# A change to a kernel

A Trainium2 kernel in raw Bass. Each change is traced through the code before it is run; then its result is given, and at the end why.

## The kernel

This version passes the check below. Parts that the changes do not touch are left out, as marked.

~~~python
from contextlib import ExitStack
import numpy as np
import concourse.bass as bass
from concourse import mybir
F32 = mybir.dt.float32
U32 = mybir.dt.uint32
ALU = mybir.AluOpType
ACT = mybir.ActivationFunctionType
AX = mybir.AxisListType
P = 128
EPS = 1e-5
class Attention:
    def __init__(self, index, heads_per_step, keys, remainder_width, scale, bodies):
        self.index = index
# ... lines 15 to 25 left out
def flamingo(nc, t_in, out):
    B, S, D = t_in["x"].shape
    T = B * S
    NT = T // P
    DK = D // P
    _, NKEY, DC = t_in["ctx_768"].shape
    CK = DC // 2
    KEYS = B * NKEY
    INNER = t_in["L0_xattn_Wq"].shape[1]
    NC = INNER // P
# ... lines 36 to 42 left out
                   [(0, 1, True, 0, 0, 0), (1, 5, False, 0, 0, 0), (5, 6, True, 0, 0, 0), (6, 7, True, 0, 0, 0),
                    (7, 8, True, 0, 0, 0)])
# ... lines 45 to 51 stand in the diff
        sems = {}
        def sem(name):
            if name not in sems:
                sems[name] = ctx.enter_context(nc.semaphore(name))
            return sems[name]
        banks = ctx.enter_context(nc.psum_tensor("banks", [P, 8, 512], F32))
        x = sb("x", [P, NT, D])
        ident = sb("ident", [P, P])
        gates = sb("gates", [P, 4])
# ... lines 61 to 64 left out
        zero_eps = sb("zero_eps", [P, 2])
# ... lines 66 to 70 left out
        gated_bo = sb("gated_bo", [P, D])
        ctxT = sb("ctxT", [CK, 2, KEYS])
        ctx_rem1 = sb("ctx_rem1", [CK, 2, P])
        BLK = 4 * P
        NB = T // BLK
        CYCLES = 3
        ones = sb("ones", [P, P])
        before = sb("before", [P, P])
# ... lines 79 to 91 left out
        V = reg_a.part(2 * NC * 3 * P, "p (b c i n) -> p b c i n", b=2, c=NC, i=3)
# ... lines 93 to 108 left out
        twist = reg_a.part(4 * D * NB, "p (t d) -> p t d", d=D)
# ... lines 110 to 134 left out
        def late(n, pattern="p n -> p n", rows=P, **dims):
            view = w1_region[0:rows, at[0]:at[0] + n]
            at[0] += n
            return view.rearrange(pattern, **dims) if dims else view
        cur = late(NT * D, "p (t d) -> p t d", t=NT)
# ... lines 140 to 145 left out
        gw2, gw3 = late(64), late(1, rows=64)
        gb1, gb2, gb3 = late(1), late(1, rows=64), late(1)
        reach = late(1)
        gw3_wide = late(P, rows=64)
        mean_sb = late(4, "p (k b) -> p k b", k=DK)
        g1, g2, g3 = late(2), late(2, rows=64), late(2)
        half_b4, half_gb3 = late(1), late(1)
# ... lines 153 to 158 stand in the diff
        y_pair = late(4 * D, "p (r i d) -> p r i d", r=2, i=2)
        coef = late(NT * 4, "p (t q) -> p t q", t=NT)
# ... lines 161 to 164 left out
        top_at = sb("top_at", [P, NT, 8], U32)
# ... lines 166 to 174 left out
        slot_now = sb("slot_now", [P, 2, TOP], U32)
# ... lines 176 to 179 left out
        tiles_base = sb("tiles_base", [P, E])
        iota_e = sb("iota_e", [P, E])
# ... lines 182 to 188 stand in the diff
        owner = sb("owner", [1, SLOTS], mybir.dt.int32)
        xn_rows = nc.dram_tensor("xn_rows", [T, D], F32, kind="Internal").ap()
        y_slots = nc.dram_tensor("y_slots", [SLOTS * P, D], F32, kind="Internal").ap()
# ... lines 192 to 204 left out
        def finals(eng, *names_counts):
            for name, count in names_counts:
                eng.wait_ge(sem(name), count)
        def load_keys_values(eng, layer):
            for w, dst, name in (("Wk", Wk, "wk_in"), ("Wv", Wv, "wv_in")):
                src = t_in[f"L{layer}_xattn_{w}"].rearrange("(k p) n -> p k n", p=CK)
                eng.dma_start(dst, src).then_inc(sem(name), 16)
        def load_attention(eng, layer):
            n = f"L{layer}_xattn_"
            eng.dma_start(Wq[:], t_in[n + "Wq"].rearrange("(k p) n -> p k n", p=P)).then_inc(sem("wq_in"), 16)
            wo, bo = ("Wo", "bo") if layer == 0 else ("Wout", "bout")
            eng.dma_start(Wo[:], t_in[n + wo].rearrange("(k p) n -> p k n", p=P)).then_inc(sem("wo_in"), 16)
            eng.dma_start(gated_bo[:], t_in[n + bo].partition_broadcast(P)).then_inc(sem("bo_in"), 16)
# ... lines 218 to 229 left out
        def pe_kv(pe, L, kinds):
            base = KV0 * L.index
            pe.wait_ge(sem("wk_in"), 16 * (L.index + 1))
            for n, (kind, a, half) in enumerate(kv_units(L)):
                if kind not in kinds:
                    continue
                if n == NC:
                    pe.wait_ge(sem("wv_in"), 16 * (L.index + 1))
                    pe.wait_ge(sem("rem_ready"), 2)
                if n >= (4 if n < NC else NC + 3):
                    pe.wait_ge(sem("kv_sb"), base + n - (3 if n < NC else 2))
                bank = kv_bank(n)
                for k in range(2):
                    if kind == "k":
                        o, l, r = bank[:, 0:KEYS], Wk[:, k, a * P:(a + 1) * P], ctxT[:, k, :]
                    else:
                        r = Wv[:, k, half * 512:(half + 1) * 512]
                        start = a * (NKEY if L.index == 0 else P)
                        l = ctxT[:, k, start:start + P] if kind == "v" else (
                            ctx_rem[:, k, a, :] if L.index == 0 else ctx_rem1[:, k, :])
# ... lines 250 to 259 stand in the diff
                if kind == "k" and L.index == 0:
                    for i in range(2):
                        rows = slice(64 * i, 64 * i + 64)
                        last = dve.tensor_scalar_mul(K0[rows, :, a, i * NKEY:(i + 1) * NKEY],
                                                     bank[rows, 0:KEYS].rearrange("p (b n) -> p b n", b=2), L.scale)
                elif kind == "k":
                    last = dve.tensor_scalar(K1[:, a, 0:KEYS], bank[:, 0:KEYS], L.scale, 0.0, ALU.mult, ALU.add,
                                             accum_out=kmean[:, a:a + 1])
                elif kind == "v" and L.index == 0:
                    for i in range(2):
                        last = dve.tensor_copy(
                            V[:, a, half * 4:half * 4 + 4, i, i * 64:(i + 1) * 64],
                            bank.rearrange("p (c i n) -> p c i n", c=4, i=2)[:, :, i, :])
                elif kind == "v":
                    last = dve.tensor_copy(V[:, 0, half * 4:half * 4 + 4, a, :],
                                           bank.rearrange("p (c n) -> p c n", c=4))
                else:
                    for j in range(L.hs):
                        rows = slice(L.rw * j, L.rw * (j + 1))
                        blk = (2 * j) // L.hs
                        col = (j * L.dh) % P
                        for g in range(2):
                            last = dve.tensor_copy(
                                V[rows, a, half * 4 + 2 * g + blk, 2, col:col + L.dh],
                                bank[rows, (g * L.hs + j) * L.dh:(g * L.hs + j + 1) * L.dh])
                last.then_inc(sem("kv_sb"), 1)
# ... lines 286 to 311 left out
        def pe_pv(pe, g, b):
            for u in range(2):
                for i in range(3):
                    m = 2 * u + i if i < 2 else 4
                    mm = pe.matmul(o_ps[:, u * P:(u + 1) * P], V[:, b, 2 * g + u, i, :],
                                   probsT[:, g % 2, m * P:(m + 1) * P], start=(i == 0), stop=(i == 2))
            mm.then_inc(sem("o_ps"), 1)
        def pe_out(pe, r):
            for c in range(NC):
                mm = pe.matmul(misc_ps[:, 0:D], oT[:, r, c, :], Wo[:, c, :], start=(c == 0), stop=(c == NC - 1))
# ... lines 322 to 328 stand in the diff
            pe.wait_ge(sem("xt_sb"), t0 + 1)
            pe_q(pe, 0, 0)
            pe.wait_ge(sem("q_sb"), 2 * t0 + 1)
            pe_q(pe, 0, 1)
            pe.wait_ge(sem("kv_sb"), KV0 * L.index + NC)
# ... lines 334 to 340 stand in the diff
                    t = 2 * i + r
                    t_first, t_last = first and r == 0, last and r == 1
# ... lines 343 to 412 left out
        def pool_rstd(pool, t, n, which, count, slot=None):
            at = slice(t, t + n) if isinstance(t, int) else bass.ds(t, n)
            source = mean_var[:, at] if slot is None else moments[:, slot:slot + 1]
# ... lines 416 to 428 left out
        def dve_normalize(dve, t):
            dve.tensor_scalar(xn[:], tile_of(x, t), column_of(mean_var[:, :, 0], t), column_of(rstd, t),
                              ALU.subtract, ALU.mult).then_inc(sem("xn_ready"), 1)
        def mix(dve, t, r, c):
            if c == 0:
                dve.wait_ge(sem(f"gathered{r}"), 32 * (t // 2 + 1) if isinstance(t, int) else (t - r) * 16 + 32)
# ... lines 435 to 437 left out
            dve.scalar_tensor_tensor(tile_of(x, t), y_pair[:, r, c, :], column_of(w, t), tile_of(x, t),
                                     ALU.mult, ALU.add).then_inc(sem("mixed" if c else "mixed_first"), 1)
        def dve_attention(dve, L):
            t0, s0 = NT * L.index, STEPS * L.index
            if L.index == 0:
# ... lines 443 to 447 left out
                dve.wait_ge(sem("kv_zero"), 1)
            else:
                dve.wait_ge(sem("kv_zero"), 2)
            dve_kv(dve, L, "k")
            if L.index == 1:
# ... lines 453 to 458 stand in the diff
                for t in range(4):
                    aggregate(dve, t, "in", NT + 4, t == 3)
            if L.index == 1:
                dve.wait_ge(sem("kv_sb"), KV0 + NC)
# ... lines 463 to 473 left out
            def row_max(g, s):
# ... lines 475 to 485 left out
                                  ALU.subtract).then_inc(sem("shifted_done"), 1)
# ... lines 487 to 493 stand in the diff
                dve.wait_ge(sem("pt_ps"), s0 + s + 1)
# ... lines 495 to 499 left out
            def add_y(t, r):
                dve.wait_ge(sem("y_ps"), t0 + t + 1)
                dve.wait_ge(sem("xb_ready"), t0 + t + 1)
                dve.scalar_tensor_tensor(tile_of(x, t), misc_ps[:, 0:D], gates[:, L.index:L.index + 1],
                                         x_biased[:, r, :], ALU.mult, ALU.add).then_inc(sem("y_done"), 1)
            def emit(i, first, last, before, batch, after):
                for r in range(2):
                    t = 2 * i + r
                    t_first, t_last = first and r == 0, last and r == 1
                    for g in range(4):
# ... lines 510 to 531 left out
                        if g == 1 and not last:
                            dve.wait_ge(sem("xt_ps"), t0 + t + 2)
                            if L.index == 1:
                                dve.wait_ge(sem("rstd_in"), max(3, t + 2) if isinstance(t, int) else t + 2)
# ... lines 536 to 561 left out
        def act_attention(act, L):
            t0, s0 = NT * L.index, STEPS * L.index
            def evacuate_xT(t, r):
                act.wait_ge(sem("xt_ps"), t0 + t + 1)
                act.copy(xT[:, r], misc_ps[:, 0:D].rearrange("p (k n) -> p k n", k=DK)).then_inc(sem("xt_sb"), 1)
# ... lines 567 to 569 left out
            def evacuate_q(t, r, half):
                act.wait_ge(sem("q_ps"), 2 * (t0 + t) + half + 1)
# ... lines 572 to 587 left out
            def emit(i, first, last, before, batch, after):
                for r in range(2):
                    t = 2 * i + r
                    t_first, t_last = first and r == 0, last and r == 1
                    for g in range(4):
                        s = 4 * t + g
                        if not (t_last and g == 3):
                            if not (t_first and g == 0):
                                act.wait_ge(sem("p_norm"), s0 + s)
                            exponentials((g + 1) % 4, s + 1)
                        if not (t_first and g == 0):
                            evacuate_probsT(s - 1, (g - 1) % 2)
                        if not t_last:
                            if g == 0:
                                evacuate_xT(t + 1, 1 - r)
                            if g == 1:
                                evacuate_q(t + 1, 1 - r, 0)
                            if g == 2:
                                evacuate_q(t + 1, 1 - r, 1)
            bodies(act, L, emit)
            evacuate_probsT(STEPS - 1, 1)
        def slots_now(pool, t, r, reused):
# ... lines 610 to 613 left out
            if reused is not None:
                pool.wait_ge(sem("mixed"), reused if not isinstance(reused, int) else t - 1)
# ... lines 616 to 621 left out
        def pool_attention(pool, L):
            t0, s0 = NT * L.index, STEPS * L.index
            def emit(i, first, last, before, batch, after):
                for r in range(2):
                    t = 2 * i + r
                    for g in range(4):
                        s = 4 * t + g
                        pool.wait_ge(sem("recip_ready"), s0 + s + 1)
                        gathering = L.index == 1 and (not isinstance(t, int) or t + 5 < NT)
                        if g == 1 and gathering:
                            pool.wait_ge(sem("slot_now_ready"), t + 6)
                        if not (first and r == 0 and g < 2):
                            pool.wait_ge(sem("pt_ps"), s0 + s - 1)
                        pr = probs[:, g % 2, :].rearrange("p (j n) -> p j n", j=L.hs)
                        whole = normed[:, g % 2, 0:512].rearrange("p (j n) -> p j n", j=L.hs)
                        rest = normed[:, g % 2, 512:640].rearrange("p (j n) -> p j n", j=L.hs)
                        rc = recip[:, g % 2, 0:L.hs].unsqueeze(2)
                        split = L.chunks * P
                        pool.tensor_tensor(whole, pr[:, :, 0:split], rc.broadcast_to([P, L.hs, split]), ALU.mult)
                        pool.tensor_tensor(rest, pr[:, :, split:L.width], rc.broadcast_to([P, L.hs, L.rw]),
                                           ALU.mult).then_inc(sem("p_norm"), 1)
                        if L.index == 1 and g == 0 and (not isinstance(t, int) or 1 <= t <= NT - 4):
                            pool_rstd(pool, t + 3, 1, "in", t + 3, slot=3 - r)
                        if g == 0 and gathering:
                            slots_now(pool, t + 5, 1 - r, t + 4)
                        if g == 1 and gathering:
                            gather(pool, t + 5, 1 - r)
                        if g == 3 and not first:
                            pool_rstd(pool, t - 2, 1, "out", OUT * L.index + t - 1, slot=r)
                        if g == 2:
                            pool.wait_ge(sem("xn_ready"), t0 + t + 1)
                            if not first:
                                pool.wait_ge(sem("y_done"), t0 + t - 1)
                            pool.tensor_tensor(x_biased[:, r, :], tile_of(x, t), gated_bo[:],
                                               ALU.add).then_inc(sem("xb_ready"), 1)
            if L.index == 0:
# ... lines 658 to 660 left out
                pool.wait_ge(sem("bo_in"), 16)
                pool.tensor_tensor(gated_bo[:], gated_bo[:], gates[:, 0:1].broadcast_to([P, D]), ALU.mult)\
                    .then_inc(sem("gbo_ready"), 1)
                pool_rstd(pool, 4, NT - 4, "in", 2)
# ... lines 665 to 670 stand in the diff
            pe.wait_ge(sem("wr_in"), 32)
            pe.wait_ge(sem("y_done"), NT)
# ... lines 673 to 698 left out
        def dve_routing(dve):
# ... lines 700 to 705 left out
            for t in range(NT):
                dve.tensor_scalar(xn_all[:, t, :], x[:, t, :], mean_var[:, t, 0:1], rstd[:, t:t + 1],
                                  ALU.subtract, ALU.mult).then_inc(sem("xe_ready"), 1)
# ... lines 709 to 711 left out
            for t in range(NT):
                last = dve.max(top[:, t, :], logits[:, t, :])
            link(last)
            for t in range(NT):
                last = dve.max_index(top_at[:, t, :], top[:, t, :], logits[:, t, :])
# ... lines 717 to 719 left out
            for c in range(TOP):
                last = dve.tensor_tensor(chosen[:, c], iota_e[:].unsqueeze(1).broadcast_to([P, NT, E]),
                                         top_atf[:, :, c].unsqueeze(2).broadcast_to([P, NT, E]), ALU.is_equal)
            link(last)
            dve.tensor_tensor(either[:], chosen[:, 0], chosen[:, 1], ALU.add).then_inc(sem("either_ready"), 1)
            dve.wait_ge(sem("rank_ps"), 1)
            link(dve.tensor_copy(totals[:], banks[:, 5, 0:NT * E].rearrange("p (t e) -> p t e", t=NT)))
            for e in range(E):
                last = dve.tensor_tensor_scan(upto[:, :, e], ones[:, 0:NT], totals[:, :, e], 0.0, ALU.mult, ALU.add)
# ... lines 729 to 751 left out
            for c in range(TOP):
                n = slice(c * NT, (c + 1) * NT)
                last = dve.tensor_tensor(numbered[:, n], in_tile[:, n],
                                         token_id.unsqueeze(2).broadcast_to([P, NT, SLOTS]), ALU.mult)
            last.then_inc(sem("numbered_ready"), 1)
            for n in range(0, TOP * NT, 8):
                dve.tensor_tensor(in_row[:, n:n + 8], iota_row.unsqueeze(1).broadcast_to([P, 8, P]),
# ... lines 759 to 765 stand in the diff
            link(dve.tensor_scalar_mul(weight[:, 2, :], weight[:, 0, :], gates[:, 2:3]))
            dve.tensor_tensor(weight[:, 3, :], weight[:, 1, :], weight[:, 2, :], ALU.mult).then_inc(sem("weight_ready"), 1)
        def act_routing(act):
            for t in range(NT):
                act.wait_ge(sem("xet_ps"), t + 1)
                if t >= 4:
                    act.wait_ge(sem("logit_ps"), t - 3)
                act.copy(xeT[:, t % 4], banks[:, t % 4, 0:D].rearrange("p (k n) -> p k n", k=DK)).then_inc(sem("xet_sb"), 1)
# ... lines 774 to 783 stand in the diff
        def sp_experts(sp):
            ys = y_slots.rearrange("(j p) d -> p j d", p=P)
# ... lines 786 to 794 stand in the diff
        def pe_experts(pe):
            pe.wait_ge(sem("w1_in"), 16)
            pe.wait_ge(sem("owner_ready"), 1)
            pe.wait_ge(sem("token_ready"), 1)
# ... lines 799 to 803 left out
            def hidden(e, r, part):
                for k in range(DK):
                    w = W1[:, bass.ds(e, 1), k, part * H:(part + 1) * H].rearrange("p a n -> p (a n)")
                    mm = pe.matmul(banks[:, 2 * r + part, :], xgT[:, r, k, :], w, start=(k == 0), stop=(k == DK - 1))
# ... lines 808 to 810 left out
            turn_x(1, 0, 1)
            e = owner_of(pe, 0)
# ... lines 813 to 822 stand in the diff
                        if not (first and r == 0):
                            pe.wait_ge(sem("a_read"), j)
                        hidden(e_next, 1 - r, 0)
                    pe.wait_ge(sem("act_ready"), j + 1)
                    if not first:
                        pe.wait_ge(sem("at_sb"), j - 1)
                    for k in range(HK):
                        mm = pe.transpose(banks[:, 4 + r, k * P:(k + 1) * P], a_act[:, r, k * P:(k + 1) * P], ident[:])
                    mm.then_inc(sem("at_ps"), 1)
                    if not final:
# ... lines 833 to 839 stand in the diff
                    if not (first and r == 0):
                        pe.wait_ge(sem("ey_sb"), j)
                    for k in range(HK):
                        w = W2[:, bass.ds(e, 1), k, :].rearrange("p a n -> p (a n)")
                        mm = pe.matmul(o_ps[:, 0:D], actT[:, r, k, :], w, start=(k == 0), stop=(k == HK - 1))
                    mm.then_inc(sem("ey_ps"), 1)
            slot_bodies(pe, emit)
        def act_experts(act):
            def evacuate_x(j, r):
                act.wait_ge(sem("xgt_ps"), j + 1)
                act.copy(xgT[:, r], misc_ps[:, 0:D].rearrange("p (k n) -> p k n", k=DK)).then_inc(sem("xgt_sb"), 1)
            def silu(j, r):
                act.wait_ge(sem("a_read"), j + 1)
                act.activation(a_act[:, r, :], a_act[:, r, :], ACT.Silu).then_inc(sem("silu_done"), 1)
# ... lines 854 to 869 stand in the diff
            dve.wait_ge(sem("owner_ready"), 1)
            dve.wait_ge(sem("b12_in"), 32)
            def inputs(j, r, wait_free):
                e = owner_of(dve, j)
                for part, buf, ps, read in ((0, a_act, "ha_ps", "a_read"), (1, g_act, "hg_ps", "g_read")):
# ... lines 875 to 879 left out
                            dve.wait_ge(sem("act_ready"), j - 1)
                    dve.tensor_tensor(buf[:, r, :], banks[:, 2 * r + part, :],
# ... lines 882 to 891 stand in the diff
                    if not first:
                        dve.wait_ge(sem(f"ey_out{r}"), 16 * i)
                    dve.tensor_tensor(y_slot[:, r], o_ps[:, 0:D], b2[:, bass.ds(e, 1), :].rearrange("p a n -> p (a n)"),
                                      ALU.add).then_inc(sem("ey_sb"), 1)
            slot_bodies(dve, emit)
        def pool_experts(pool):
            def tokens_now(j, r):
                pool.tensor_copy(token_now[:, r:r + 1], column_of(token_of, j)).then_inc(sem("token_now_ready"), 1)
# ... lines 900 to 903 left out
            pool.wait_ge(sem("token_ready"), 1)
# ... lines 905 to 907 left out
            for j in range(2):
                pool.wait_ge(sem("token_now_ready"), j + 1)
# ... lines 910 to 926 stand in the diff
        def load_coupling(eng):
            n = "L1_ffn_"
            def ld(dst, src):
                eng.dma_start(dst, src).then_inc(sem("coupling_in"), 16)
# ... lines 931 to 939 left out
            for dst, src in ((cb2, "cn_b2"), (cb3, "cn_b3"), (gb1, "gc_b1"), (gb2, "gc_b2")):
                ld(dst, t_in[n + src].unsqueeze(1))
            for dst, src in ((cb4, "cn_b4"), (gb3, "gc_b3"), (reach, "adaptive_range")):
                ld(dst, t_in[n + src].partition_broadcast(P))
        LOADS = 16
        ORDER = [("turn", 0), ("turn", 1), ("l1", 0), ("turn", 2), ("l1", 1), ("turn", 3), ("l2", 0), ("l1", 2),
                 ("l2", 1), ("l3", 0), ("l1", 3), ("l2", 2), ("l3", 1), ("l4", 0), ("l2", 3), ("l3", 2), ("l4", 1),
# ... lines 947 to 958 stand in the diff
                    for k in range(DK):
                        for t in range(4):
                            mm = pe.transpose(banks[:, 2 * j + k, t * P:(t + 1) * P],
                                              cur[:, 4 * j + t, k * P:(k + 1) * P], ident[:])
                    mm.then_inc(sem("turn_ps"), 1)
                elif kind == "l1":
                    pe.wait_ge(sem("turn_sb"), NB * c + j + 1)
# ... lines 966 to 970 left out
                elif kind == "l2":
                    pe.wait_ge(sem("l1_sb"), NB * c + j + 1)
# ... lines 973 to 975 left out
                elif kind == "l3":
                    pe.wait_ge(sem("l2_sb"), NB * c + j + 1)
                    pe.matmul(banks[0:64, 2 * j + 1, :], cw3, h2T[:, j, :], start=True, stop=True).then_inc(sem("l3_ps"), 1)
                else:
                    pe.wait_ge(sem("l3_sb"), NB * c + j + 1)
# ... lines 981 to 996 left out
                mm.then_inc(sem("g_ps"), 1)
# ... lines 998 to 1011 stand in the diff
                dst, rows, bias = ((g1, P, gb1), (g2, 64, gb2), (g3, P, half_gb3))[n]
                src = banks[0:rows, 2 * NB - 1, 2 * n:2 * n + 2]
                act.wait_ge(sem("g_ps"), n + 1)
                if n < 2:
                    act.activation(dst, src, ACT.Gelu, bias=bias).then_inc(sem("g_sb"), 1)
                else:
                    act.activation(dst, src, ACT.Tanh, bias=bias, scale=0.5).then_inc(sem("g_sb"), 1)
# ... lines 1019 to 1025 stand in the diff
                    else:
                        a = act.copy(curT[:, j], banks[:, 2 * j:2 * j + 2, :])
                    a.then_inc(sem("turn_sb"), 1)
                elif kind == "l1":
                    act.wait_ge(sem("l1_ps"), NB * c + j + 1)
                    for m in range(2):
                        a = act.activation(h1T[:, j, m, :], banks[:, 2 * j + m, :], ACT.Gelu, bias=cb1[:, m:m + 1])
                    a.then_inc(sem("l1_sb"), 1)
                elif kind == "l2":
                    act.wait_ge(sem("l2_ps"), NB * c + j + 1)
                    act.activation(h2T[:, j, :], banks[:, 2 * j, :], ACT.Gelu, bias=cb2).then_inc(sem("l2_sb"), 1)
                elif kind == "l3":
                    act.wait_ge(sem("l3_ps"), NB * c + j + 1)
                    act.activation(h3T[0:64, j, :], banks[0:64, 2 * j + 1, :], ACT.Gelu, bias=cb3).then_inc(sem("l3_sb"), 1)
                else:
                    act.wait_ge(sem("l4_ps"), NB * c + j + 1)
                    act.activation(tf[:, 4 * j:4 * j + 4], banks[:, 2 * j, 0:4], ACT.Tanh, bias=half_b4,
# ... lines 1043 to 1049 stand in the diff
        def first_cur(dve, t):
            dve.tensor_scalar(tile_of(cur, t), tile_of(x, t), column_of(mean_var[:, :, 0], t), column_of(rstd, t),
                              ALU.subtract, ALU.mult).then_inc(sem("cur_first"), 1)
        def dve_coupling(dve):
# ... lines 1054 to 1061 left out
            dve.tensor_copy(gw3_wide, gw3.broadcast_to([64, P])).then_inc(sem("gw3_wide_ready"), 1)
            dve.wait_ge(sem("turn_sb"), NB)
            sums_of = block_sum.rearrange("p k (b j) -> p k b j", b=B)
            dve.tensor_reduce(mean_sum, sums_of, AX.X, ALU.add).then_inc(sem("level_step"), 1)
# ... lines 1066 to 1068 left out
            dve.tensor_scalar(level_part, g3, reach, 0.7, ALU.mult, ALU.mult).then_inc(sem("level_step"), 1)
            dve.wait_ge(sem("level_step"), 2)
            dve.tensor_scalar(level[:, 0, :], level_part, 1.0, 0.1, ALU.mult, ALU.add)
            dve.tensor_scalar(level[:, 1, :], level_part, -1.0, -0.1, ALU.mult, ALU.add).then_inc(sem("level_step"), 1)
            dve.wait_ge(sem("level_step"), 3)
            def coefficients(j, c):
                b = j // (NB // B)
                tiles = slice(4 * j, 4 * j + 4)
                dve.wait_ge(sem("tf_ready"), NB * c + j + 1)
                t2 = tf[:, tiles].unsqueeze(2).broadcast_to([P, 4, 2])
# ... lines 1079 to 1090 stand in the diff
                coefficients(2, c)
                coefficients(3, c)
# ... lines 1093 to 1115 stand in the diff
            c2 = t_in["ctx_768"].rearrange("b s d -> (b s) d")
            sp.dma_start(ctx_rows[:, 0:2], c2[0:256].rearrange("(r p) d -> p r d", p=P)).then_inc(sem("ctx_in"), 16)
            sp.dma_start(ctx_rows[0:KEYS - 256, 2], c2[256:KEYS]).then_inc(sem("ctx_in"), 16)
            sp.dma_start(x[:, 0:4], xs[:, 0:4]).then_inc(sem("x_first"), 16)
            load_keys_values(sp, 0)
            for name, g in (("g_xattn", 0), ("g_ffn", 2)):
                sp.dma_start(gates[:, g:g + 2], t_in[name].partition_broadcast(P)).then_inc(sem("gates_in"), 16)
            load_attention(sp, 0)
            sp.dma_start(x[:, 4:NT], xs[:, 4:NT]).then_inc(sem("x_rest"), 16)
            sp.dma_start(Wr[:], t_in["L0_ffn_Wr"].rearrange("(k p) e -> p k e", p=P)).then_inc(sem("wr_in"), 16)
            sp.dma_start(br[:], t_in["L0_ffn_br"].partition_broadcast(P)).then_inc(sem("wr_in"), 16)
            sp.dma_start(W1, t_in["L0_ffn_W1"].rearrange("e (k p) n -> p e k n", p=P)).then_inc(sem("w1_in"), 16)
            sp.wait_ge(sem("xe_ready"), NT)
            sp.dma_start(xn_rows.rearrange("(t p) d -> p t d", p=P), xn_all).then_inc(sem("xn_stored"), 16)
            sp.dma_start(b1[:], t_in["L0_ffn_b1"].rearrange("e n -> (e n)").partition_broadcast(P)
                         .rearrange("p (e n) -> p e n", e=E)).then_inc(sem("b12_in"), 16)
            sp.dma_start(b2[:], t_in["L0_ffn_b2"].rearrange("e n -> (e n)").partition_broadcast(P)
                         .rearrange("p (e n) -> p e n", e=E)).then_inc(sem("b12_in"), 16)
# ... lines 1134 to 1140 stand in the diff
            for j in range(NB):
                sp.wait_ge(sem("x_final"), j + 1)
                sp.dma_start(outs[:, 4 * j:4 * j + 4], x[:, 4 * j:4 * j + 4]).then_inc(sem("stored"), 16)
            sp.wait_ge(sem("stored"), 16 * NB)
        @block.gpsimd
        def _(pool):
# ... lines 1147 to 1151 left out
            pool.iota(slot_start, [[P, SLOTS]], base=0, channel_multiplier=0, allow_small_or_imprecise_dtypes=True)
# ... lines 1153 to 1155 left out
            pool.wait_ge(sem("ones_ready"), 1)
            pool.affine_select(out=before[:], in_=ones[:], compare_op=ALU.is_gt, fill=0.0, base=0,
# ... lines 1158 to 1164 stand in the diff
            pool.wait_ge(sem("ident_zero"), 1)
            pool.affine_select(out=ident[:], in_=ident[:], compare_op=ALU.not_equal, fill=1.0, base=0,
                               pattern=[[-1, P]], channel_multiplier=1).then_inc(sem("ident_ready"), 1)
            pool.memset(K0, 0.0)
            pool.memset(V, 0.0).then_inc(sem("kv_zero"), 1)
            pool.memset(probs, 0.0).then_inc(sem("pads_zero"), 1)
# ... lines 1171 to 1189 stand in the diff
        def _(act):
            act.wait_ge(sem("gates_in"), 32)
            act.activation(gates[:], gates[:], ACT.Tanh).then_inc(sem("gates_ready"), 1)
# ... lines 1193 to 1198 left out
        def _(dve):
            dve.wait_ge(sem("ctxT_ps"), 1)
            dve.tensor_copy(ctxT[:, :, :], banks[0:CK, 0:2, 0:KEYS]).then_inc(sem("ctxT_ready"), 1)
            dve.wait_ge(sem("ctxT_ready"), 1)
            dve.wait_ge(sem("rem_zero"), 1)
            for j in range(4):
                for k in range(2):
                    last = dve.tensor_copy(ctx_rem[:, k, :, j * 32:j * 32 + NKEY - P],
                                           ctxT[:, k, :].rearrange("p (b n) -> p b n", b=2)[:, :, P:NKEY])
            last.then_inc(sem("rem_ready"), 1)
            for j in range(2):
                last = dve.tensor_copy(ctx_rem1[:, :, j * 64:j * 64 + KEYS - 256], ctxT[:, :, 256:KEYS])
            last.then_inc(sem("rem_ready"), 1)
# ... lines 1212 to 1253 left out
~~~

## The check

Each version is built for the chip and then run in the instruction-level simulator with its race detector on. The run must end, and the outputs must be finite and agree with the reference within bounds. A version can fail by a data race, a semaphore race, a deadlock, NaN or inf, wrong values, a read of memory that it has not written, or a refusal by the build. The simulator fills memory that was never written with NaN and refuses most reads of bytes that still belong to an earlier tile. The race detector takes semaphore waits and drains, with what follows from them, as order. Queue order serves between TensorE's matmuls and transposes, except in the row-tile case below; on another engine it does not order a compute instruction's write after an earlier compute instruction's read, whatever the distance. It also counts as data races, when nothing orders them, two engines on one PSUM bank and 32-partition quadrant, reads included; two matmuls from different row tiles of one tiling mode into one bank and quadrant; and two Pool instructions in which different Q7 cores both read or both write the same 16 partitions, the cores being counted from each operand's start partition. A wait on an engine's compute instruction covers its earlier compute instructions. Most reads of SBUF or PSUM bytes last written under another tensor's name are refused, padding included.

## Change 1, to the kernel above

~~~diff
--- before.py
+++ after.py
@@ -45,7 +45,7 @@
     STEPS = 4 * NT
     TOP = 2
     SLOTS = (TOP * T + E * (P - 1)) // P
-    SLOTS += SLOTS % 2
+    assert SLOTS % 2 == 1
     with ExitStack() as ctx:
         def sb(name, shape, dt=F32):
             return ctx.enter_context(nc.sbuf_tensor(name, shape, dt))
@@ -153,6 +153,7 @@
         slope = late(2)
         level = late(4, "p (q b) -> p q b", q=2)
         level_part = late(2)
+        gelu_table = late(1)
         block_sum = late(DK * NB, "p (k j) -> p k j", k=DK)
         mean_sum = late(4, "p (k b) -> p k b", k=DK)
         tf = late(NT)
@@ -182,7 +183,7 @@
         iota_t = sb("iota_t", [P, NT])
         slot_part = sb("slot_part", [P, 2, TOP, NT])
         slot_low = sb("slot_low", [P, TOP, NT], U32)
-        token_of = sb("token_of", [P, SLOTS + 1], U32)
+        token_of = sb("token_of", [P, SLOTS], U32)
         token_now = sb("token_now", [P, 2], U32)
         owner_cmp = xT.ap().rearrange("p r k n -> p (r k n)")[0:1, 0:SLOTS * E].rearrange("p (s e) -> p s e", s=SLOTS)
         owner_f = sb("owner_f", [1, SLOTS])
@@ -250,10 +251,10 @@
                         o = bank
                     mm = pe.matmul(o, l, r, start=(k == 0), stop=(k == 1))
                 mm.then_inc(sem("kv_ps"), 1)
-        def dve_kv(dve, L, kinds):
+        def dve_kv(dve, L, kinds, part=None):
             base = KV0 * L.index
             for n, (kind, a, half) in enumerate(kv_units(L)):
-                if kind not in kinds:
+                if kind not in kinds or (part is not None and n != NC + part):
                     continue
                 dve.wait_ge(sem("kv_ps"), base + n + 1)
                 bank = kv_bank(n)
@@ -322,7 +323,7 @@
             mm.then_inc(sem("y_ps"), 1)
         def pe_attention(pe, L):
             t0, s0 = NT * L.index, STEPS * L.index
-            pe_kv(pe, L, "k")
+            pe_kv(pe, L, "k" if L.index == 0 else "kv")
             pe.wait_ge(sem("xn_ready"), t0 + 1)
             pe_transpose_x(pe, xn)
             pe.wait_ge(sem("wq_in"), 16 * (L.index + 1))
@@ -334,7 +335,7 @@
             if L.index == 1:
                 pe.wait_ge(sem("kmean_done"), 1)
             pe_scores(pe, L, 0, 0, 0, 0)
-            pe_kv(pe, L, "vr")
+            pe_kv(pe, L, "vr" if L.index == 0 else "r")
             pe.wait_ge(sem("kv_sb"), KV0 if L.index == 0 else KV1)
             def emit(i, first, last, before, batch, after):
                 for r in range(2):
@@ -453,6 +454,7 @@
                 for t in range(4):
                     for c in range(TOP):
                         mix(dve, t, t % 2, c)
+                    dve_kv(dve, L, "v", part=t)
                 for t in range(4):
                     dve.wait_ge(sem("mixed"), t + 1)
                     stats_of(dve, t, "in")
@@ -487,7 +489,7 @@
                 dve.wait_ge(sem("shifted_done"), s + 1)
                 dve.tensor_tensor(bias1[:, g % 2, 0:2], shifted[:, g % 2, 0:2], m, ALU.add).then_inc(sem("bias_ready"), 1)
             row_max(0, 0)
-            dve_kv(dve, L, "vr")
+            dve_kv(dve, L, "vr" if L.index == 0 else "r")
             if L.index == 0:
                 dve.wait_ge(sem("rstd_in"), 2)
             def evacuate_probsT(s, parity):
@@ -665,6 +667,10 @@
                 pool.wait_ge(sem("gbo_ready"), 1)
             else:
                 pool_rstd(pool, 0, 4, "in", 3)
+                pool.wait_ge(sem("bo_in"), 32)
+                pool.tensor_tensor(gated_bo[:], gated_bo[:], gates[:, 1:2].broadcast_to([P, D]), ALU.mult)\
+                    .then_inc(sem("gbo_ready"), 1)
+                pool.wait_ge(sem("gbo_ready"), 2)
             bodies(pool, L, emit)
             pool_rstd(pool, NT - 2, 2, "out", OUT * (L.index + 1))
         def pe_routing(pe):
@@ -759,7 +765,7 @@
                                   row_of[:, n:n + 8].unsqueeze(2).broadcast_to([P, 8, P]), ALU.is_equal)\
                     .then_inc(sem("in_row_ready"), 1)
             dve.wait_ge(sem("token_ps"), 1)
-            dve.tensor_copy(token_of[:, 0:SLOTS], banks[:, 6, 0:SLOTS]).then_inc(sem("token_ready"), 1)
+            dve.tensor_copy(token_of[:], banks[:, 6, 0:SLOTS]).then_inc(sem("token_ready"), 1)
             dve.wait_ge(sem("margin_exp"), 1)
             link(dve.tensor_scalar_add(weight[:, 2, :], weight[:, 1, :], 1.0))
             link(dve.reciprocal(weight[:, 0, :], weight[:, 2, :]))
@@ -774,10 +780,15 @@
             act.wait_ge(sem("margin_ready"), 1)
             act.activation(weight[:, 1, :], weight[:, 0, :], ACT.Exp).then_inc(sem("margin_exp"), 1)
         def slot_bodies(eng, emit):
-            emit(0, True, False)
+            emit(0)
             with eng.Fori(1, SLOTS // 2 - 1) as i:
-                emit(i, False, False)
-            emit(SLOTS // 2 - 1, False, True)
+                emit(i)
+            emit(SLOTS // 2 - 1)
+            emit(SLOTS // 2)
+        def is_tile(j):
+            return not isinstance(j, int) or j < SLOTS
+        def body_tiles(i):
+            return [(2 * i + r, r) for r in range(2) if is_tile(2 * i + r)]
         def owner_of(eng, j):
             return eng.value_load(owner[0:1, j:j + 1] if isinstance(j, int) else owner[0:1, bass.ds(j, 1)],
                                   min_val=0, max_val=E - 1)
@@ -786,9 +797,9 @@
             sp.wait_ge(sem("xn_stored"), 16)
             sp.wait_ge(sem("logit_ps"), NT)
             load_keys_values(sp, 1)
-            def emit(i, first, last):
-                for r in range(2):
-                    j = 2 * i + r
+            def emit(i):
+                first = isinstance(i, int) and i == 0
+                for j, r in body_tiles(i):
                     sp.wait_ge(sem("ey_sb"), j + 1)
                     sp.dma_start(tile_of(ys, j), y_slot[:, r]).then_inc(sem(f"ey_out{r}"), 16)
             slot_bodies(sp, emit)
@@ -813,10 +824,10 @@
             hidden(e, 0, 0)
             hidden(e, 0, 1)
             pe.wait_ge(sem("w2_in"), 16)
-            def emit(i, first, last):
-                for r in range(2):
-                    j = 2 * i + r
-                    final = last and r == 1
+            def emit(i):
+                first = isinstance(i, int) and i == 0
+                for j, r in body_tiles(i):
+                    final = not is_tile(j + 1)
                     if not final:
                         e_next = owner_of(pe, j + 1)
                         pe.wait_ge(sem("xgt_sb"), j + 2)
@@ -833,7 +844,7 @@
                         if not (first and r == 0):
                             pe.wait_ge(sem("g_read"), j)
                         hidden(e_next, 1 - r, 1)
-                    if not last:
+                    if is_tile(j + 2):
                         turn_x(j + 2, i + 1, r)
                     e = owner_of(pe, j)
                     pe.wait_ge(sem("at_sb"), j + 1)
@@ -854,16 +865,16 @@
             evacuate_x(0, 0)
             evacuate_x(1, 1)
             silu(0, 0)
-            def emit(i, first, last):
-                for r in range(2):
-                    j = 2 * i + r
+            def emit(i):
+                first = isinstance(i, int) and i == 0
+                for j, r in body_tiles(i):
                     act.wait_ge(sem("at_ps"), j + 1)
                     if not first:
                         act.wait_ge(sem("ey_ps"), j - 1)
                     act.copy(actT[:, r], banks[:, 4 + r, :].rearrange("p (k n) -> p k n", k=HK)).then_inc(sem("at_sb"), 1)
-                    if not (last and r == 1):
+                    if is_tile(j + 1):
                         silu(j + 1, 1 - r)
-                    if not last:
+                    if is_tile(j + 2):
                         evacuate_x(j + 2, r)
             slot_bodies(act, emit)
         def dve_experts(dve):
@@ -882,10 +893,10 @@
                                       b1[:, bass.ds(e, 1), part * H:(part + 1) * H].rearrange("p a n -> p (a n)"),
                                       ALU.add).then_inc(sem(read), 1)
             inputs(0, 0, False)
-            def emit(i, first, last):
-                for r in range(2):
-                    j = 2 * i + r
-                    if not (last and r == 1):
+            def emit(i):
+                first = isinstance(i, int) and i == 0
+                for j, r in body_tiles(i):
+                    if is_tile(j + 1):
                         inputs(j + 1, 1 - r, not (first and r == 0))
                     e = owner_of(dve, j)
                     dve.wait_ge(sem("ey_ps"), j + 1)
@@ -910,17 +921,18 @@
                 gather_x(j)
             pool.wait_ge(sem("xg_in0"), 16)
             tokens_now(2, 0)
-            def emit(i, first, last):
-                for r in range(2):
-                    j = 2 * i + r
-                    if not last:
+            def emit(i):
+                first = isinstance(i, int) and i == 0
+                for j, r in body_tiles(i):
+                    if is_tile(j + 2):
                         pool.wait_ge(sem("xgt_ps"), j + 1)
                         pool.wait_ge(sem("token_now_ready"), j + 3)
                     pool.wait_ge(sem("silu_done"), j + 1)
                     pool.wait_ge(sem("g_read"), j + 1)
                     pool.tensor_tensor(a_act[:, r, :], a_act[:, r, :], g_act[:, r, :], ALU.mult).then_inc(sem("act_ready"), 1)
-                    if not last:
+                    if is_tile(j + 2):
                         gather_x(r)
+                    if is_tile(j + 3):
                         pool.wait_ge(sem(f"xg_in{1 - r}"), 16 * (i + 1 + r))
                         tokens_now(j + 3, 1 - r)
             slot_bodies(pool, emit)
@@ -947,12 +959,17 @@
                  ("l3", 3), ("l4", 2), ("l4", 3)]
         def cycles(eng, emit):
             emit(0)
-            with eng.Fori(1, CYCLES) as c:
+            with eng.Fori(1, CYCLES - 1) as c:
                 emit(c)
+            emit(CYCLES - 1)
+        def is_first(c):
+            return isinstance(c, int) and c == 0
+        def is_last(c):
+            return isinstance(c, int) and c == CYCLES - 1
         def pe_coupling(pe):
             def stage(kind, j, c):
                 if kind == "turn":
-                    if isinstance(c, int):
+                    if is_first(c):
                         pe.wait_ge(sem("cur_first"), 4 * j + 4)
                     else:
                         pe.wait_ge(sem("cur_ready"), NB * (c - 1) + j + 1)
@@ -998,14 +1015,15 @@
             pe.wait_ge(sem("coupling_in"), 16 * LOADS)
             def emit(c):
                 for kind, j in ORDER:
-                    if isinstance(c, int) and (kind, j) in AFTER:
+                    if is_first(c) and (kind, j) in AFTER:
                         global_layer(AFTER.index((kind, j)))
-                    if isinstance(c, int) and (kind, j) == ("l1", NB - 1):
+                    if is_first(c) and (kind, j) == ("l1", NB - 1):
                         pe.wait_ge(sem("g_sb"), 3)
                     stage(kind, j, c)
             cycles(pe, emit)
         AFTER = [("l1", 2), ("l2", 1), ("l3", 0)]
         def act_coupling(act):
+            act.activation(gelu_table, zero_eps[:, 0:1], ACT.Gelu)
             act.wait_ge(sem("coupling_in"), 16 * LOADS)
             act.wait_ge(sem("halves_ready"), 1)
             def global_layer(n):
@@ -1019,7 +1037,7 @@
             def stage(kind, j, c):
                 if kind == "turn":
                     act.wait_ge(sem("turn_ps"), NB * c + j + 1)
-                    if isinstance(c, int):
+                    if is_first(c):
                         for k in range(DK):
                             a = act.activation(curT[:, j, k, :], banks[:, 2 * j + k, :], ACT.Copy,
                                                accum_out=block_sum[:, k, j:j + 1])
@@ -1043,7 +1061,7 @@
                                    scale=0.5).then_inc(sem("tf_ready"), 1)
             def emit(c):
                 for kind, j in ORDER:
-                    if isinstance(c, int) and (kind, j) in AFTER:
+                    if is_first(c) and (kind, j) in AFTER:
                         global_layer(AFTER.index((kind, j)))
                     stage(kind, j, c)
             cycles(act, emit)
@@ -1079,12 +1097,33 @@
                 dve.tensor_scalar(coef[:, tiles, 0:4:3], t2, slope[:, 0:1], level[:, 0, b:b + 1], ALU.mult, ALU.add)
                 dve.tensor_scalar(coef[:, tiles, 1:3], t2, slope[:, 1:2], level[:, 1, b:b + 1], ALU.mult, ALU.add)\
                     .then_inc(sem("coef_ready"), 1)
+            def twisted(j):
+                return twist[:, 4 * j:4 * j + 4, :]
             def update(j, c):
                 tiles = slice(4 * j, 4 * j + 4)
                 dve.wait_ge(sem("twist_ready"), NB * c + j + 1)
-                dve.tensor_tensor(cur[:, tiles, :], cur[:, tiles, :], twist[:, tiles, :], ALU.add)\
+                dve.tensor_tensor(cur[:, tiles, :], cur[:, tiles, :], twisted(j), ALU.add)\
                     .then_inc(sem("cur_ready"), 1)
+            def gain(j, source, name):
+                tiles = slice(4 * j, 4 * j + 4)
+                dve.scalar_tensor_tensor(x[:, tiles, :], source, gates[:, 3:4], x[:, tiles, :],
+                                         ALU.mult, ALU.add).then_inc(sem(name), 1)
+            def last_twist(j):
+                dve.wait_ge(sem("coef_ready"), NB * (CYCLES - 1) + j + 1)
+                twist_half(dve, j, 1).then_inc(sem("half_twisted"), 1)
+                dve.wait_ge(sem("half_twisted"), j + 1)
+                dve.wait_ge(sem("twist_ready"), NB * (CYCLES - 1) + j + 1)
+                dve.wait_ge(sem("x_partial"), j + 1)
+                gain(j, twisted(j), "x_final")
             def emit(c):
+                if is_last(c):
+                    for j in range(NB):
+                        dve.wait_ge(sem("cur_ready"), NB * c + j + 1)
+                        gain(j, cur[:, 4 * j:4 * j + 4, :], "x_partial")
+                    for j in range(NB):
+                        coefficients(j, c)
+                        last_twist(j)
+                    return
                 coefficients(0, c)
                 coefficients(1, c)
                 update(0, c)
@@ -1093,23 +1132,22 @@
                 for j in range(1, NB):
                     update(j, c)
             cycles(dve, emit)
-            for j in range(NB):
-                tiles = slice(4 * j, 4 * j + 4)
-                dve.wait_ge(sem("cur_ready"), NB * (CYCLES - 1) + j + 1)
-                dve.scalar_tensor_tensor(x[:, tiles, :], cur[:, tiles, :], gates[:, 3:4], x[:, tiles, :],
-                                         ALU.mult, ALU.add).then_inc(sem("x_final"), 1)
+        def twist_half(eng, j, h):
+            tiles = slice(4 * j, 4 * j + 4)
+            src = slice(128, 256) if h == 0 else slice(0, 128)
+            return eng.tensor_tensor(
+                twist[:, tiles, h * 128:(h + 1) * 128].rearrange("p t (s n) -> p t s n", s=2),
+                cur[:, tiles, src].rearrange("p t (s n) -> p t s n", s=2),
+                coef[:, tiles, 2 * h:2 * h + 2].unsqueeze(3).broadcast_to([P, 4, 2, 64]), ALU.mult)
         def pool_coupling(pool):
-            with pool.Fori(0, CYCLES) as c:
+            def emit(c):
                 for j in range(NB):
-                    tiles = slice(4 * j, 4 * j + 4)
                     pool.wait_ge(sem("coef_ready"), NB * c + j + 1)
-                    for h in range(2):
-                        src = slice(128, 256) if h == 0 else slice(0, 128)
-                        p = pool.tensor_tensor(
-                            twist[:, tiles, h * 128:(h + 1) * 128].rearrange("p t (s n) -> p t s n", s=2),
-                            cur[:, tiles, src].rearrange("p t (s n) -> p t s n", s=2),
-                            coef[:, tiles, 2 * h:2 * h + 2].unsqueeze(3).broadcast_to([P, 4, 2, 64]), ALU.mult)
-                    p.then_inc(sem("twist_ready"), 1)
+                    half = twist_half(pool, j, 0)
+                    if not is_last(c):
+                        half = twist_half(pool, j, 1)
+                    half.then_inc(sem("twist_ready"), 1)
+            cycles(pool, emit)
         @block.sync
         def _(sp):
             xs = t_in["x"].rearrange("b s d -> (b s) d").rearrange("(t p) d -> p t d", p=P)
@@ -1134,7 +1172,7 @@
             sp.dma_start(W2[:], t_in["L0_ffn_W2"].rearrange("e (k p) n -> p e k n", p=P)).then_inc(sem("w2_in"), 16)
             sp_experts(sp)
             for r in range(2):
-                sp.wait_ge(sem(f"ey_out{r}"), 16 * (SLOTS // 2))
+                sp.wait_ge(sem(f"ey_out{r}"), 16 * ((SLOTS + 1 - r) // 2))
             load_attention(sp, 1)
             load_coupling(sp)
             outs = out.rearrange("b s d -> (b s) d").rearrange("(t p) d -> p t d", p=P)
@@ -1158,7 +1196,6 @@
                                pattern=[[1, P]], channel_multiplier=-1).then_inc(sem("before_ready"), 1)
             pool.memset(zero_eps[:, 0:1], 0.0)
             pool.memset(zero_eps[:, 1:2], EPS)
-            pool.memset(token_of[:, SLOTS:], 0)
             pool.memset(minus_half[:], -0.5).then_inc(sem("eps_ready"), 1)
             pool.memset(ctx_rem, 0.0)
             pool.memset(ctx_rem1[:], 0.0).then_inc(sem("rem_zero"), 1)
@@ -1171,19 +1208,15 @@
             pool_attention(pool, L0)
             pool_experts(pool)
             pool.wait_ge(sem("ey_sb"), SLOTS)
-            pool.memset(V[:, 0], 0.0).then_inc(sem("kv_zero"), 1)
+            pool.memset(V[:, 0, :, 2, :], 0.0).then_inc(sem("kv_zero"), 1)
             for r in range(2):
-                pool.wait_ge(sem(f"ey_out{r}"), 16 * (SLOTS // 2))
+                pool.wait_ge(sem(f"ey_out{r}"), 16 * ((SLOTS + 1 - r) // 2))
             for t in range(5):
                 slots_now(pool, t, t % 2, None if t < 2 else t - 1)
                 pool.wait_ge(sem("slot_now_ready"), t + 1)
                 gather(pool, t, t % 2)
                 if t == 1:
                     pool.memset(probs, 0.0).then_inc(sem("pads_zero"), 1)
-                    pool.wait_ge(sem("bo_in"), 32)
-                    pool.tensor_tensor(gated_bo[:], gated_bo[:], gates[:, 1:2].broadcast_to([P, D]), ALU.mult)\
-                        .then_inc(sem("gbo_ready"), 1)
-                    pool.wait_ge(sem("gbo_ready"), 2)
             pool_attention(pool, L1)
             pool_coupling(pool)
         @block.scalar
~~~

### Trace

1. Hunks in order.
 - SLOTS is asserted odd and no longer rounded up.
 - `gelu_table = late(1)` takes one column of w1_region. `token_of` loses its extra column.
 - `dve_kv` gains `part`. `pe_kv` for L1 runs "kv" early and "r" later. DVE copies one v unit after each tile's two mixes.
 - The L1 `gated_bo` scaling moves into `pool_attention`.
 - `slot_bodies` becomes emit(0), a loop, emit(SLOTS//2-1), emit(SLOTS//2), with guards `is_tile` on SP, PE, ACT, DVE and Pool.
 - `cycles` becomes emit(0), Fori(1, CYCLES-1), emit(CYCLES-1), with `is_first` and `is_last`.
 - ACT gains a dummy Gelu.
 - The last coupling cycle on DVE is new: `x_partial`, `half_twisted`, `last_twist`. Pool does only half 0 there.
 - The ey_out totals change. The V memset shrinks to i=2.

2. Sizes. ORDER names blocks 0..3, so NB=4, T=2048 and NT=16. SLOTS is (4096 + 127E)//128. With E=8 that is 5112//128 = 39, odd. The line defining E is not printed; 39 is used below. The loop end is exclusive: the old form, emit(0) plus Fori(1, CYCLES), must give three cycles, since CYCLES is 3, and so must Pool's old Fori(0, CYCLES).

3. Expert loop: is every tile run once? emit(0) gives tiles 0,1; Fori(1,18) gives i=1..17, tiles 2..35; emit(18) gives 36,37; emit(19) gives only 38, since `is_tile(39)` is false. That makes 39 tiles.
 PE at j=36 turns tile 38, at j=37 it does hidden for 38, and at j=38 it is final. ACT evacuates x of 38 at j=36 and does silu(38) at j=37.

4. Pool's token counts. Tokens 0,1,2 are issued ahead, then j+3 for j=0..35, ending at 38 for 39 increments. At j=36 the wait is token_now_ready 39, which is met. At j=35 (i=17, r=1) the wait is xg_in0 at 16*19=304. Gathers of parity 0 up to tile 36 number 19, and tile 36 was gathered at j=34. The highest column read of token_of is 38, inside [P, 39].

5. Stores. Parity 0 has 20 tiles and parity 1 has 19; (39+1-r)//2 gives 20 and 19, so the SP and Pool waits match. DVE at i=19, r=0 waits for ey_out0 at 304, the store of tile 36, before reusing y_slot 0. These fit.

6. V zeroing. L1 v units write `V[:, 0, half*4:half*4+4, a, :]` for a=0,1 and both halves, over all 128 rows and columns. Together they fill i=0 and i=1; the r units need zeros only in i=2, which the smaller memset writes. DVE waited `kv_zero` 2 before these copies, so they follow Pool's wait for ey_sb SLOTS.

7. Early v units on PE. With NC=8 (V's c runs over two halves of four), the v units are n=8..11. Unit 11 waits for kv_sb base+9, which is v unit 8 copied.
 Could this lock with DVE? DVE copies unit 8 after mix of tile 0. That mix depends on Pool's gathers of tile 0, and those wait neither for `mixed` nor for PE's v units. No cycle appears.
 Could a v unit overwrite an expert bank still being read? Unit n=4 already waits for kv_sb base+1, and that increment follows DVE's last o_ps read. A wait covers DVE's earlier instructions, so this is ordered.
 Whether v banks differ from k banks depends on `kv_bank`, which is left out. The separate first-wait threshold NC+3 suggests a distinct rotation of three, but the line is not shown.

8. gated_bo. Pool waits `bo_in` 32, multiplies, increments gbo_ready to 2 and waits for it before any x_biased. Its only printed reader is Pool's x_biased add, which comes later. Order holds.

9. Dummy Gelu. It reads zero_eps[:, 0:1], written by Pool's memset long before; ACT has waited on p_norm, a later Pool instruction. The output column is written only here and never read. PE's W1 reads ended before the L1 work that ACT waited on. SBUF operands are legal on ScalarE.

10. Coupling counts, PE and ACT. For c=0 PE waits for cur_first; for c=1 it waits for cur_ready 1..4; for c=2 it waits for cur_ready 4*(2-1)+j+1 = 5..8. So cycle k's updates are numbered 4k+1..4k+4, and the input of cycle 2 is number 5..8.

11. DVE by hand. emit(0): four `update` calls, cur_ready reaches 4. Loop c=1: four more, cur_ready reaches 8. emit(2): `is_last(2)` holds, the first instruction is
 `dve.wait_ge(sem("cur_ready"), NB * c + j + 1)` with c=2, j=0, that is 9.
 Who raises it to 9? The printed increment is `.then_inc(sem("cur_ready"), 1)` in `update`. The last cycle takes the `is_last` branch and ends with `return`, so update is never called there. The removed tail had the same threshold, NB*(CYCLES-1)+j+1 = 9..12, but then cycle 2 still ran four updates, making 12.

12. Can a hidden increment supply the ninth? PE's wait for 1 in cycle 1 means that block 0 was updated once, so no earlier increment can stand in the count without letting PE read `cur` too soon. Pool increments twist_ready, ACT increments tf_ready and turn_sb, and `first_cur` increments cur_first. None touches cur_ready. The DVE is the sole printed source and is itself the waiter.

13. What follows. DVE stops at 9 with the semaphore at 8. PE and ACT can finish cycle 2 up to tf_ready. Pool waits for coef_ready 9, which DVE would issue after the blocked waits. SP waits for x_final 1, never raised. The run stalls on every schedule.

14. The rest of the last cycle, briefly. DVE writes half 1 of twist after coef_ready; Pool writes half 0, in disjoint columns. Gain waits for both. x_partial precedes the final gain. These would be ordered but are not reached.

15. Weighing. The certain fault is the DVE waiting for cur_ready 9 when only eight updates occur before it. The unseen kv_bank map is the one place where an earlier race could arise; nothing printed shows one. The forecast is a deadlock in the last coupling cycle.

Verdict before the run: it deadlocks (chance of passing: 3 in 100).

### Result

The version deadlocked.

~~~text
DeadlockException: Deadlock detected!
simulate(): machine quiescent with 16 timeline(s) still parked — deadlock:
  core 0 I-1241: parked on SemWait { wait: SyncWait { sync_type: semaphore, id: 157, ant_name: Some("coef_ready"), wait_mode: sem_ge_imm, wait_value: Some(9), wait_reg: None }, receive_overhead_ns: 35 }
  core 0 I-132: parked on SemWait { wait: SyncWait { sync_type: semaphore, id: 120, ant_name: Some("x_final"), wait_mode: sem_ge_imm, wait_value: Some(1), wait_reg: None }, receive_overhead_ns: 0 }
  core 0 I-4703: parked on SemWait { wait: SyncWait { sync_type: semaphore, id: 218, ant_name: Some("cur_ready"), wait_mode: sem_ge_imm, wait_value: Some(9), wait_reg: None }, receive_overhead_ns: 7 }
[cut]
~~~

## Trying a fix

Step 11 found it: the message parks one instruction on cur_ready 9, which only eight updates feed; coef_ready 9 and x_final 1 starve behind it. The wait must name the previous cycle's update, NB * (c - 1) + j + 1. The output below is cut.

~~~diff
--- before.py
+++ after.py
@@ -1119,5 +1119,5 @@
                 if is_last(c):
                     for j in range(NB):
-                        dve.wait_ge(sem("cur_ready"), NB * c + j + 1)
+                        dve.wait_ge(sem("cur_ready"), NB * (c - 1) + j + 1)
                         gain(j, cur[:, 4 * j:4 * j + 4, :], "x_partial")
                     for j in range(NB):
~~~

The thresholds become 5 to 8, each raised by cycle 1's update of the same block, so the read of cur is ordered and coef_ready can reach 9. The waits on coef_ready, half_twisted, twist_ready and x_partial order the new twist and gains. The remaining risk is a fault first exposed in the last cycle, or an earlier race around the left-out kv_bank; neither shows in printed lines. Chance of passing: 88 in 100.

The patched version passed the check.

The run confirms the new threshold: the deadlock is gone and the check passes, though the patched version was not run on a chip. The patch cures the fault and adds no order beyond what is needed, since each `gain` waits for the update of its own block in cycle 1. It gives up no part of the change: the split last twist stays. The other hunks passed together, and no run tested one alone.

## Why change 1 failed

A wait may ask for no more increments than are made before it or can still come without it. The rule comes from the code's own counts and the message.

Before the change, the tail used the same threshold after the third cycle's four updates, which brought the count to 12.

A chip would hang too (not run): the debugging page of the Trainium skill lists unsatisfiable semaphore waits as a cause of hangs.

The trace in hindsight. Steps 11 and 12 decided it, and both hold: DVE is the sole printed source of the increments and also the waiter. Step 13's consequences on Pool and SP match the message.

Steps 2 to 5 use the 39 tiles that follow from a guessed E of 8. Step 7 leaves `kv_bank` open because its lines are left out. The failing run stopped in the last coupling cycle, with no earlier fault reported. The patched version passes with the odd `SLOTS`, the early v units and the smaller V memset unchanged, which settles those doubts for the checker. No second fault appeared.

To carry over. When the last trip of a loop is given its own branch that drops the increments, recount every wait on that semaphore against the increments made before it or still able to come without it. A threshold that was right after the full last trip is too high by that trip's share.
